# Closing rows of groups 29 and 30 shared among Vector, Scalar and Pool, with the TensorE tail reordered and the finishing counts renumbered

A Trainium2 kernel in raw Bass, reviewed for correctness before it was run.

## The reference

~~~python
import numpy as np
import jax
import jax.numpy as jnp
def _softmax(x, axis=-1):
    return jax.nn.softmax(x, axis=axis)
def _gelu(x):
    return jax.nn.gelu(x, approximate=True)
def _silu(x):
    return jax.nn.silu(x)
def _sigmoid(x):
    return jax.nn.sigmoid(x)
def _layernorm(x, axis=-1, eps=1e-05):
    m = jnp.mean(x, axis=axis, keepdims=True)
    v = jnp.var(x, axis=axis, keepdims=True)
    return (x - m) / jnp.sqrt(v + eps)
def _scatter_add(tgt, idx, src, axis=0):
    return tgt.at[idx].add(src)
def _segment_sum(src, seg, n):
    return jax.ops.segment_sum(src, seg, n)
kernel_name = 'mk_cond_resid_d1_seqx_r2_6301cc'
def setup_inputs(seed: int=0):
    np.random.seed(seed)
    _w = jnp.asarray
    def _rec_inputs():
        import jax
        import jax.numpy as jnp
        _rk = jax.random.key(seed)
        x = -0.0002928 + 1 * jax.random.normal(jax.random.fold_in(_rk, 1), (8, 512, 512), jnp.float32)
        _lenS = 512 - jax.random.randint(jax.random.fold_in(_rk, 7), (8,), 0, max(1, 512 // 4) + 1, jnp.int32)
        _lenS2 = 512 - jax.random.randint(jax.random.fold_in(_rk, 8), (8,), 0, max(1, 512 // 4) + 1, jnp.int32)
        cond_1024 = 0.0061147 + 1.02565 * jax.random.normal(jax.random.fold_in(_rk, 11), (8, 512), jnp.float32)
        return (x, cond_1024)
    x, cond_1024 = _rec_inputs()
    def _L0_cond_setup():
        import jax, jax.numpy as jnp
        import numpy as np
        D_MODEL = 512
        NUM_HEADS = 16
        HEAD_DIM = D_MODEL // NUM_HEADS
        def _split_heads(t):
            B, S, _ = t.shape
            return t.reshape(B, S, NUM_HEADS, HEAD_DIM).transpose(0, 2, 1, 3)
        key = jax.random.key(seed)
        ks = jax.random.split(key, 8)
        B, S = (4, 512)
        scale = 1.0 / np.sqrt(D_MODEL)
        return {'x': jax.random.normal(ks[0], (B, S, D_MODEL), jnp.float32), 'tokens': jax.random.normal(ks[1], (B, 1, D_MODEL), jnp.float32), 'Wq': jax.random.normal(ks[2], (D_MODEL, D_MODEL), jnp.float32) * scale, 'bq': jnp.zeros((D_MODEL,), jnp.float32), 'Wk': jax.random.normal(ks[3], (D_MODEL, D_MODEL), jnp.float32) * scale, 'bk': jnp.zeros((D_MODEL,), jnp.float32), 'Wv': jax.random.normal(ks[4], (D_MODEL, D_MODEL), jnp.float32) * scale, 'bv': jnp.zeros((D_MODEL,), jnp.float32)}
    _L0_cond_all = _L0_cond_setup()
    _L0_cond_in = {k: v for k, v in _L0_cond_all.items() if k in ('Wq', 'bq', 'Wk', 'bk', 'Wv', 'bv')}
    del _L0_cond_all
    return {'x': x, 'cond_1024': cond_1024, 'L0_cond_Wq': _L0_cond_in['Wq'], 'L0_cond_bq': _L0_cond_in['bq'], 'L0_cond_Wk': _L0_cond_in['Wk'], 'L0_cond_bk': _L0_cond_in['bk'], 'L0_cond_Wv': _L0_cond_in['Wv'], 'L0_cond_bv': _L0_cond_in['bv']}
def reference(x, cond_1024, L0_cond_Wq, L0_cond_bq, L0_cond_Wk, L0_cond_bk, L0_cond_Wv, L0_cond_bv):
    import jax
    import jax.numpy as jnp
    def _L0_cond_ref(x, tokens, Wq, bq, Wk, bk, Wv, bv):
        import jax, jax.numpy as jnp
        import numpy as np
        D_MODEL = 512
        NUM_HEADS = 16
        HEAD_DIM = D_MODEL // NUM_HEADS
        def _split_heads(t):
            B, S, _ = t.shape
            return t.reshape(B, S, NUM_HEADS, HEAD_DIM).transpose(0, 2, 1, 3)
        Q = _split_heads(x @ Wq.T + bq)
        K = _split_heads(x @ Wk.T + bk)
        V = _split_heads(x @ Wv.T + bv)
        tQ = _split_heads(tokens @ Wq.T + bq)
        tK = _split_heads(tokens @ Wk.T + bk)
        cQ = Q + tQ
        cK = K + tK
        scores = jnp.einsum('bhqd,bhkd->bhqk', cQ, cK) / jnp.sqrt(jnp.float32(HEAD_DIM))
        attn = jax.nn.softmax(scores, axis=-1)
        out = jnp.einsum('bhqk,bhkd->bhqd', attn, V)
        B, H, S, hd = out.shape
        return out.transpose(0, 2, 1, 3).reshape(B, S, D_MODEL)
    x = x + _L0_cond_ref(x, cond_1024[:, None, :], L0_cond_Wq, L0_cond_bq, L0_cond_Wk, L0_cond_bk, L0_cond_Wv, L0_cond_bv)
    return x
_drawn_inputs = setup_inputs
def setup_inputs(seed=0):
    import zlib
    import numpy as np
    out = dict(_drawn_inputs(seed))
    spreads = {'L0_cond_bq': (0.0, 0.38), 'L0_cond_bk': (0.0, 0.8), 'L0_cond_bv': (0.0, 0.1)}
    factors = {}
    for name, (base, spread) in spreads.items():
        noise = np.random.default_rng([zlib.crc32(name.encode()), seed]).standard_normal(out[name].shape)
        drawn = base * np.exp(spread * noise) if base else spread * noise
        out[name] = jnp.asarray(drawn.astype(out[name].dtype))
    for name, factor in factors.items():
        out[name] = (out[name] * factor).astype(out[name].dtype)
    return out
~~~

## The kernel before

This version passed the check below.

Parts that the change does not touch are left out, as marked.

~~~python
from contextlib import ExitStack
import concourse.bass as bass
from concourse import mybir
F32 = mybir.dt.float32
F32R = mybir.dt.float32r
ALU = mybir.AluOpType
ACT = mybir.ActivationFunctionType
AXX = mybir.AxisListType.X
P = 128
B, S, D = 8, 512, 512
H, HD = 16, 32
KC = D // P
G = B * KC
NSLOT = 3
NB = 2
SLOTS = 16
SCALE = float(HD) ** -0.5
FIN = 4
HALF = S // 2
WARM, V_AHEAD, Q_LO_BEHIND, OPENING = 4, 8, 22, 25
FIRST_ORDER = ((0, 0, 6), (1, 0, 3), (0, 6, 12), (1, 3, 12))
FIRST_MAXIMA = (0, 1, 1, 1, 2, 1, 1, 1, 1, 1, 1, 1, 1, 1, 1, 1)
MAX_LEAD = 9
FIRST_PROJ = (1, 2, 3, 3, 3, 3, 3, 2, 2, 2, 2, 2, 2, 2, 2, 2)
PROJ = (1, 1, 2, 2, 3, 3, 3, 3, 3, 3, 3, 2, 2, 2, 2, 1)
VALUES_AT, TOTALS_BEHIND = 1, 1
TURN_AT = 8
V_AT, X_COND_AT, X_AT, Q_HI_AT, K_HI_AT = 6, 2, 4, 10, 16
Q_LO_AT, K_LO_AT = 11, 17
FINISH_AT = (1, 1, 1, 1)
SUMS_AT = (4, 6)
BIAS_AT = 3
EARLY = 7
MAXIMA = ((1, 1, 1, 2, 1, 0, 2, 0, 1, 1, 1, 1, 2, 1, 0, 2),
# ... lines 35 to 39 left out
LATE = (("q", 28), ("k", 28), ("q", 29), ("k", 29), ("q", 30), ("k", 30), ("q", 31), ("k", 31),
        ("v", 28), ("v", 29), ("v", 30), ("v", 31))
LATE_PROJ = ((1, 0, 3, 4, 4, 3, 3, 3, 0, 4, 1, 2, 3, 1, 2, 4),
             (0, 0, 4, 0, 4, 4, 1, 5, 1, 3, 1, 3, 2, 1, 1, 1),
             (2, 1, 5, 2, 4, 3, 2, 4, 4, 0, 3, 3, 1, 2, 1, 1),
             (1, 0, 1, 1, 2, 1, 2, 2, 1, 1, 1, 1, 1, 1, 1, 1),
             (1, 1, 1, 1, 1, 0, 2, 1, 1, 1, 1, 1, 1, 1, 1, 1),
             (1, 1, 1, 0, 0, 0, 0, 0, 0, 0, 0, 0, 0, 0, 0, 0))
LATE_HI = ((4, 10), (15, 22), (31, 34), (39, 43))
LATE_LO = ((5, 13), (16, 24), (32, 34), (40, 47))
LATE_V = (50, 59, 72, 83)
VALUES_AT_END = ((29, 5), (30, 4), (30, 8), (30, 12), (31, 1), (31, 6), (31, 12))
END_TURN_AT = (5, 7)
END_BANKS = ((2, 5, 3), (2, 8, 4))
ALONE_29, ALONE_30 = (3,), (2, 3)
LAST_ORDER = (2, 0, 3)
def cond_attention(nc, xT, condT, wqT, wkT, wvT, biasT, outT):
    with ExitStack() as ctx:
        def sb(name, shape, dt=F32):
            return ctx.enter_context(nc.sbuf_tensor(name, shape, dt))
        def sem(name):
            return ctx.enter_context(nc.semaphore(name))
        Qs = sb("Qs", [P, NSLOT, 4, S], F32R)
        Ks = sb("Ks", [P, NSLOT, 4, S], F32R)
        Pt = sb("Pt", [P, KC, 4, S])
        A = sb("A", [P, 4, S])
        room = nc.sbuf_base
        sb("weights", [P, 6, KC, D])
        after = room + 4 * 4 * KC * D
        Wh = nc.alloc_sbuf_tensor_at("Wh", [P, 2, KC, D], F32R, offset=room)
# ... lines 70 to 77 left out
        V = sb("V", [P, 2, KC, D])
# ... lines 79 to 81 left out
        res = sb("res", [P, S])
        rr = sb("rr", [P, S])
        ot = sb("ot", [P, S])
        rc = sb("rc", [P, 16])
# ... lines 86 to 95 left out
        b2 = sb("b2", [P, 2, KC])
        vb = sb("vb", [P, KC, B])
        bank = [ctx.enter_context(nc.psum_tensor(f"bank{i}", [P, 512], F32)) for i in range(8)]
        MXB = bank[0:2]
        STB = bank[2:4]
        OB = bank[4:6]
        RB = bank[6:8]
# ... lines 103 to 110 left out
        d_res = sem("d_res")
        d_res_last = sem("d_res_last")
        d_out = sem("d_out")
        p_sel = sem("p_sel")
# ... lines 115 to 133 left out
        v_w = sem("v_w")
        v_x = sem("v_x")
        v_lo = sem("v_lo")
        v_mx = sem("v_mx")
        v_mt = sem("v_mt")
        v_mp = sem("v_mp")
        v_s = sem("v_s")
        v_f = sem("v_f")
        v_cs = sem("v_cs")
        v_mh = sem("v_mh")
        v_ml = sem("v_ml")
        a_rb = sem("a_rb")
        v_h = sem("v_h")
        p_h = sem("p_h")
        t_tc = sem("t_tc")
        t_vb = sem("t_vb")
        t_pj = sem("t_pj")
        t_vj = sem("t_vj")
        t_mx = sem("t_mx")
        t_st = sem("t_st")
        t_pv = sem("t_pv")
        t_l = sem("t_l")
        wdram = [wqT, wkT, wvT]
        wraw = [Pt[:, 0, :, :], Pt[:, 1, :, :], V[:, 1, :, :]]
        xraw = Pt[:, 3, :, :]
        turns = {}
        AHEAD = {("q", 1): STB[0], ("k", 1): STB[1]}
        def ring_bank(use):
            return AHEAD[use] if use in AHEAD else RB[turns[use] % NB]
        def freed(use):
            kind, g = use
# ... lines 165 to 179 left out
        def st_bank(u):
            i = st_bank_of[u]
            return STB[i] if i < 2 else v_bank() if i == 2 else MXB[1]
        def o_bank(g):
            return {G - 3: other_bank(), G - 2: OB[1], G - 1: OB[0]}[g] if g >= G - 3 else OB[g % 2]
        def sums_bank():
            return o_bank(G - 3)
        def hi_part(qk, g):
            return A[:, qk, :].bitcast(F32R) if g == 1 else hi[:, qk, :]
        def lo_part(qk, g):
            return A[:, 2 + qk, :].bitcast(F32R) if g == 1 else lo[:, qk, :]
        def parts_before(g):
            return {0: None, 1: None, 2: 0}.get(g, g - 1)
        def stack_home(g):
            if g < G - 4:
                return g % NSLOT, g // NSLOT + 1
            return (NSLOT, 1) if g == G - 4 else ((g - 4) % NSLOT, (g - 4) // NSLOT + 2)
        def stack_before(g):
            return g - NSLOT if g < G - 4 else g - 4
        def stack_landed(e, qk, g):
            home, n = stack_home(g)
            e.wait_ge(d_st[home][qk], 16 * (3 * n + (n - 1 if qk == 0 else 0)))
        def stacked(qk, g):
            home, _ = stack_home(g)
            return (Xh, Xl)[qk][:, 0, :, :] if home == NSLOT else (Qs, Ks)[qk][:, home, :, :]
        def maxima_at(t, n):
            return FIRST_MAXIMA[n] if t == 0 else 1 if t < G - EARLY else MAXIMA[t - (G - EARLY)][n] if t < G - 1 else 0
        def exponentials(g):
            return Pt2 if g in (G - 3, G - 1) else Pt
        def added_up(g):
            return {G - 4: V[:, 0, :, :], G - 3: A2[:, :, :], G - 1: V[:, 0, :, :]}.get(g, A[:, :, :])
        def alone_of(g):
            return {G - 3: ALONE_29, G - 2: ALONE_30}[g]
        def parts_before_end(g):
            return sum(len(alone_of(i)) + 1 for i in (G - 3, G - 2) if i <= g)
        def additions(g, kc):
            return 3 * g + kc - sum(len(alone_of(i)) for i in (G - 3, G - 2) if i < g)
        def res_rows(g):
            i = g - (G - 4)
            return (hi, lo)[i // 2][:, i % 2, :].bitcast(F32) if i >= 0 else res[:, :]
        def out_rows(g):
            return ends[:, g - (G - 4), :] if g >= G - 4 else ot[:, :]
        def st_unit(g, kc, j):
            return SLOTS * g + 4 * kc + j + 1
        def finished(g, i):
            return FIN * g + i
        def due(t, n, at, ahead, first=0):
            g = t - at // SLOTS + ahead
            return g if n == at % SLOTS and first <= g < G else None
        def projected(t, n, at, late_at):
            for g in (t + 3, t + 2):
                if 3 <= g < G - 4 and SLOTS * (g - 3) + at == SLOTS * t + n:
                    return g
            for g, slot in enumerate(late_at, G - 4):
                if SLOTS * (G - EARLY) + slot == SLOTS * t + n:
                    return g
            return None
        def tensor_program(e):
            order = []
            def take(use):
                if use in AHEAD:
                    return ring_bank(use)
                turns[use] = len(order)
                order.append(use)
                if len(order) > NB:
                    e.wait_ge(*freed(order[-1 - NB]))
                return ring_bank(use)
            def x_wait(b, kc):
                if b == 0:
                    e.wait_ge(v_x, kc + 1)
                else:
                    e.wait_ge(p_x, KC * (b - 1) + kc + 1)
            def project_qk(qk, g, n):
                b, c = divmod(g, KC)
                kc, i = divmod(n, 3)
                use = ("qk"[qk], g)
                if n == 0:
# ... lines 257 to 288 left out
            def condition_sum(bk):
                e.wait_ge(p_sel, 5)
                e.wait_ge(a_tc, 1)
                for c in range(KC):
                    for j in range(4):
                        m = e.matmul(bk[32 * j:32 * j + 32, 32 + c * B:32 + (c + 1) * B],
                                     rr[:, c * P + 32 * j:c * P + 32 * j + 32], sel[:, 0:B], start=True, stop=True)
                m.then_inc(t_vb, 1)
            def project_v(g, n):
                b, c = divmod(g, KC)
                kc, i = divmod(n, 3)
                use = ("v", g)
                if n == 0:
# ... lines 302 to 311 left out
            def project(kind, g, n):
                if kind == "v":
                    project_v(g, n)
                else:
                    project_qk("qk".index(kind), g, n)
            def maxima(u, total=None):
                g, m = divmod(u, SLOTS)
                qc, j = divmod(m, 4)
                q, k = stacked(0, g), stacked(1, g)
                if u >= 2:
                    e.wait_ge(v_mx, u - 1)
                if total is not None:
                    e.wait_ge(v_f, finished(total, 1))
                if m == 0:
                    stack_landed(e, 0, g)
# ... lines 327 to 334 left out
            def scores(g, n):
                kc, j = divmod(n, 4)
                q, k = stacked(0, g), stacked(1, g)
                if n == 0:
# ... lines 339 to 342 left out
                elif u < 2:
                    e.wait_ge(v_lo, 3 + u)
                elif st_bank_of[u] == 2:
                    e.wait_ge(a_v, G)
                else:
                    e.wait_ge(v_mx, SLOTS * G)
                e.matmul(st_bank(u)[:, :], k[:, j, kc * P:(kc + 1) * P], q[:, j, :],
                         start=True, stop=True).then_inc(t_st, 1)
            def values(g, chunks):
                b, c = divmod(g, KC)
                if 0 in chunks:
                    if g == G - 3:
                        e.wait_ge(v_ml, 1)
                    elif g >= G - 2:
                        e.wait_ge(v_f, finished(g - 3, FIN))
                    elif g >= 2:
                        e.wait_ge(v_f, finished(g - 2, FIN))
                if g == 1 and 0 in chunks:
                    e.wait_ge(v_vb, 1)
                for kc in chunks:
                    if c == 0:
                        e.wait_ge(a_v, KC * b + kc + 1)
                    e.wait_ge(a_e, st_unit(g, kc, 3))
                    for j in range(4):
                        h = 4 * c + j
                        m = e.matmul(o_bank(g)[32 * j:32 * j + 32, :], V[:, b % 2, kc, h * HD:(h + 1) * HD],
                                     exponentials(g)[:, kc, j, :], start=(kc == 0), stop=(kc == KC - 1))
                    m.then_inc(t_pv, 1)
            def totals(g, bk):
                e.wait_ge(v_s, 2 * (g + 1))
                for j in range(4):
# ... lines 374 to 376 left out
            def end_totals(g):
                e.wait_ge(v_mx, SLOTS * G)
                e.wait_ge(v_f, finished(g - 1, 1))
                totals(g, MXB[0])
            def chunk_totals(g):
                e.wait_ge(v_f, finished(g - 1, 1))
                e.wait_ge(v_cs, 2 * parts_before_end(g))
                first = parts_before_end(g - 1)
                for i in range(first, parts_before_end(g)):
                    for j in range(4):
                        m = e.matmul(MXB[0][32 * j:32 * j + 32, 0:16], sel[:, :], chunks_sums[:, i, j, :],
                                     start=(i == first), stop=(i == parts_before_end(g) - 1))
                m.then_inc(t_l, 1)
            def last_sums(parts):
                g = G - 1
                for kc in parts:
                    if kc == LAST_ORDER[0]:
                        e.wait_ge(v_f, finished(G - 3, FIN))
                    if kc == 0:
                        e.wait_ge(p_a, additions(G - 1, 1))
                    else:
                        e.wait_ge(a_e, st_unit(g, kc, 3))
                    for j in range(4):
                        m = e.matmul(sums_bank()[32 * j:32 * j + 32, :], ones[:, :],
                                     added_up(g)[:, j, :] if kc == 0 else exponentials(g)[:, kc, j, :],
                                     start=(kc == LAST_ORDER[0]), stop=(kc == LAST_ORDER[-1]))
                if LAST_ORDER[-1] in parts:
                    m.then_inc(t_l, 1)
            warm_up()
            for qk, n0, n1 in FIRST_ORDER:
                for n in range(n0, n1):
                    project_qk(qk, 0, n)
# ... lines 409 to 424 left out
            for t in range(G):
# ... lines 426 to 432 left out
                for n in range(SLOTS):
                    scores(t, n)
                    count = 0
                    if t < G - EARLY:
                        count = (PROJ if t else FIRST_PROJ)[n]
                    elif t < G - 1:
                        count = LATE_PROJ[t - (G - EARLY)][n]
                    todo = work[done:done + count]
                    done += len(todo)
                    for m in range(maxima_at(t, n)):
                        if m > 0:
# ... lines 444 to 467 left out
                    elif (t, n) == VALUES_AT_END[2]:
                        values(G - 3, (0, 1))
                    elif (t, n) == VALUES_AT_END[3]:
                        values(G - 3, (2,))
                        end_totals(G - 4)
                        values(G - 3, (3,))
                    elif (t, n) == VALUES_AT_END[4]:
                        values(G - 2, (0, 1))
                    elif (t, n) == VALUES_AT_END[5]:
                        values(G - 2, (2,))
                        chunk_totals(G - 3)
                        values(G - 2, (3,))
                    elif (t, n) == VALUES_AT_END[6]:
                        values(G - 1, (0, 1))
            last_sums(LAST_ORDER[:1])
            chunk_totals(G - 2)
            last_sums(LAST_ORDER[1:])
            values(G - 1, (2, 3))
        def scalar_program(e):
            def w_hi(qk, c):
                e.wait_ge(d_w[qk][c], 16)
                e.activation(Wh[:, qk, c, :], wraw[qk][:, c, :], ACT.Copy).then_inc(a_w, 1)
            def wv_hi(kc):
                e.wait_ge(d_w[2][kc], 16)
                e.activation(Wvh[:, kc, :], wraw[2][:, kc, :], ACT.Copy).then_inc(a_wv, 1)
            def x0_hi(kc):
                e.wait_ge(d_x0[kc], 16)
                e.activation(Xh[:, 0, kc, :], xraw[:, kc, :], ACT.Identity, bias=cond[:, kc, 0:1]).then_inc(a_x, 1)
            def x_cond(b, kc):
                n = KC * (b - 1) + kc
                x = xr[:, n % 2, :]
                e.wait_ge(d_x[n % 2], 16 * (n // 2 + 1))
                e.activation(x, x, ACT.Identity, bias=cond[:, kc, b:b + 1]).then_inc(a_xc, 1)
            def x_hi(b, kc):
                n = KC * (b - 1) + kc
# ... lines 503 to 507 left out
            def copy_part():
                e.wait_ge(t_tc, 1)
                e.activation(rr[:, :], OB[1][:, :], ACT.Copy).then_inc(a_tc, 1)
            def qk_hi(qk, g):
                b, c = divmod(g, KC)
                e.wait_ge(t_pj, 2 * g + qk + 1)
                if qk == 0 and g == 0:
                    e.wait_ge(v_b2, 1)
                if (before := parts_before(g)) is not None:
                    stack_landed(e, qk, before)
                e.activation(hi_part(qk, g), ring_bank(("qk"[qk], g))[:, :], ACT.Identity,
                             bias=b2[:, qk, c:c + 1]).then_inc(a_hi, 1)
            def v_copy(g):
                b, c = divmod(g, KC)
                e.wait_ge(t_vj, g + 1)
                if b >= 2 and c == 0:
                    e.wait_ge(t_pv, KC * KC * (b - 1))
                e.activation(V[:, b % 2, c, :], ring_bank(("v", g))[:, :], ACT.Copy).then_inc(a_v, 1)
            def exps(g, n):
                kc, j = divmod(n, 4)
                u = SLOTS * g + n
                if n == 0 and g == G - 3:
                    e.wait_ge(t_pj, 2 * G)
                elif j == 0 and g >= 1 and g != G - 3:
                    before = g - 1 if g < G - 3 else g - 2
                    e.wait_ge(t_pv, KC * before + kc + 1)
                    if before == G - 3 and kc in ALONE_29:
                        e.wait_ge(v_cs, 2)
                    else:
                        e.wait_ge(p_a, additions(before, max(kc, 1)))
                if g == 0 and j == 3 and kc < 2:
                    e.wait_ge(p_w, KC + 3 + kc)
                e.wait_ge(t_st, u + 1)
                e.activation(exponentials(g)[:, kc, j, :], st_bank(u)[:, :], ACT.Exp, scale=SCALE).then_inc(a_e, 1)
            e.dma_start(cond[:, :, :], condT).then_inc(d_c, 16)
            e.wait_ge(v_c, 1)
            e.activation(rc[:, :], res[:, 0:16], ACT.Copy)
            e.wait_ge(d_c, 16)
            x0_hi(0)
            w_hi(0, 0)
            x0_hi(1)
            w_hi(1, 0)
            x0_hi(2)
            x0_hi(3)
            w_hi(0, 1)
            qk_hi(0, 0)
            w_hi(1, 1)
            wv_hi(0)
            qk_hi(1, 0)
# ... lines 557 to 568 left out
            w_hi(0, 3)
            w_hi(1, 3)
            v_copy(2)
            x_cond(1, 2)
            x_hi(1, 2)
            qk_hi(0, 2)
            e.wait_ge(v_mt, 1)
            rows = stacked(0, 0)[96:98, :, :].rearrange("h j (q a i) -> h (j q) a i", a=4, i=32)
            for a in (2, 3):
                e.dma_start(rows[:, :, a, :].bitcast(F32), mt[32 * a:32 * a + 32, 0, :]).then_inc(d_mr[0], 16)
            qk_hi(1, 2)
            for t in range(G):
                for n in range(SLOTS):
                    exps(t, n)
                    if (g := projected(t, n, V_AT, LATE_V)) is not None:
                        v_copy(g)
                    if (g := due(t, n, X_COND_AT, 3, 3)) is not None and g + KC < G:
                        x_cond(g // KC + 1, g % KC)
                    if (g := due(t, n, X_AT, 3, 3)) is not None and g + KC < G:
                        x_hi(g // KC + 1, g % KC)
                    if (g := projected(t, n, Q_HI_AT, [at[0] for at in LATE_HI])) is not None:
                        qk_hi(0, g)
                    if (g := projected(t, n, K_HI_AT, [at[1] for at in LATE_HI])) is not None:
                        qk_hi(1, g)
            g = G - 1
            b, c = divmod(g, KC)
            half = res_rows(g)[:, 0:HALF]
            e.wait_ge(d_res_last, 64)
            e.activation(half, half, ACT.Identity, bias=vb[:, c, b:b + 1]).then_inc(a_rb, 1)
            e.wait_ge(p_h, 1)
            e.dma_start(outT[b, c * P:(c + 1) * P, 0:HALF], out_rows(g)[:, 0:HALF]).then_inc(d_out, 16)
        def vector_program(e):
            def w_lo(qk, c):
                e.wait_ge(a_w, 2 * c + qk + 1)
                e.tensor_tensor(Wl[:, qk, c, :], wraw[qk][:, c, :], Wh[:, qk, c, :].bitcast(F32),
                                ALU.subtract).then_inc(v_w, 1)
            def x0_lo(kc):
                e.wait_ge(a_x, kc + 1)
                e.scalar_tensor_tensor(Xl[:, 0, kc, :], xraw[:, kc, :], cond[:, kc, 0:1], Xh[:, 0, kc, :].bitcast(F32),
                                       ALU.add, ALU.subtract).then_inc(v_x, 1)
            def no_maxima(sl):
                e.memset(Qs[96:128, sl, :, :].bitcast(F32), 0.0).then_inc(v_z, 1)
            def value_bias(bk):
                e.wait_ge(t_vb, 1)
                e.tensor_tensor(vb[:, :, :], bqk[:, 2, :].unsqueeze(2).to_broadcast([P, KC, B]),
                                bk[:, 32:32 + KC * B].rearrange("p (c b) -> p c b", b=B), ALU.subtract).then_inc(v_vb, 1)
            def qk_lo(qk, g):
                b, c = divmod(g, KC)
                if qk == 0 and g == 0:
                    e.wait_ge(v_b2, 1)
                e.wait_ge(a_hi, 2 * g + qk + 1)
                if (before := parts_before(g)) is not None:
                    stack_landed(e, qk, before)
                e.scalar_tensor_tensor(lo_part(qk, g), ring_bank(("qk"[qk], g))[:, :], b2[:, qk, c:c + 1],
                                       hi_part(qk, g).bitcast(F32), ALU.add, ALU.subtract).then_inc(v_lo, 1)
            def row_maxima(u):
                g, m = divmod(u, SLOTS)
                qc, j = divmod(m, 4)
                if m == 0 and g >= 2:
                    e.wait_ge(p_ml, g - 1)
# ... lines 629 to 641 left out
            def maxima_turned(g):
                if g < G - 1:
                    e.wait_ge(p_ml, g + 1)
                else:
                    e.wait_ge(v_ml, 1)
                if g >= 2:
                    e.wait_ge(d_mr[g % 2], 64 * (g // 2))
                e.transpose(mt[:, g % 2, :], mx[:, g % 2, :].bitcast(F32)).then_inc(v_mt, 1)
            def key_sums(g, i):
                if i == 0:
                    e.wait_ge(p_a, additions(g, 3))
                    if g >= 2:
                        e.wait_ge(t_l, g - 1)
                e.tensor_reduce(part_sums[:, g % 2, 2 * i:2 * i + 2, :].rearrange("p j n -> p (j n)"),
                                added_up(g)[:, 2 * i:2 * i + 2, :].rearrange("p j (n i) -> p (j n) i", i=32), AXX, ALU.add,
                                apply_transpose=True).then_inc(v_s, 1)
            def sums_inverted(g, bk):
                e.wait_ge(t_l, g + 1)
                if g >= 1:
                    e.wait_ge(v_f, finished(g - 1, FIN))
                e.reciprocal(rc[:, :], bk[:, 0:16]).then_inc(v_f, 1)
            def last_sums_inverted():
                g = G - 1
                e.wait_ge(t_l, g + 1)
                e.wait_ge(v_f, finished(g - 1, FIN))
                e.transpose(rr[:, :], sums_bank()[:, :]).then_inc(v_s, 1)
                e.wait_ge(v_s, 2 * (G - 3) + 1)
                e.reciprocal(rc[:, :], rr[:, :].rearrange("p (n i) -> p n i", i=32)[:, :, 0]).then_inc(v_f, 1)
            def chunk_sums(g, n):
                alone = alone_of(g)
                i = parts_before_end(g - 1) + n
                if n < len(alone):
                    e.wait_ge(a_e, st_unit(g, alone[n], 3))
                    of = exponentials(g)[:, alone[n], :, :]
                else:
                    e.wait_ge(p_a, additions(g, 3 - len(alone)))
                    of = added_up(g)
                for h in (0, 2):
                    e.tensor_reduce(chunks_sums[:, i, h:h + 2, :].rearrange("p j n -> p (j n)"),
                                    of[:, h:h + 2, :].rearrange("p j (n i) -> p (j n) i", i=32), AXX, ALU.add,
                                    apply_transpose=True).then_inc(v_cs, 1)
            def inverse_turned(g):
                e.wait_ge(v_f, finished(g, 1))
                e.transpose(rr[:, :].rearrange("p (n i) -> p n i", i=32),
                            rc[:, :].unsqueeze(2).to_broadcast([P, 16, 32])).then_inc(v_f, 1)
            def normalised(g):
                O = o_bank(g)
                e.wait_ge(v_f, finished(g, 2))
                e.wait_ge(t_pv, KC * (g + 1))
                e.tensor_tensor(O[:, :], O[:, :], rr[:, :], ALU.mult).then_inc(v_f, 1)
            def added(g):
                O = o_bank(g)
                b, c = divmod(g, KC)
                e.wait_ge(v_f, finished(g, 3))
                if g == 0:
                    e.wait_ge(v_vb, 1)
                if g < G - 4:
                    e.wait_ge(d_res, 16 * (g + 1))
                else:
                    e.wait_ge(d_res_last, 64)
                if 1 <= g < G - 4:
                    e.wait_ge(d_out, 16 * g)
                e.scalar_tensor_tensor(out_rows(g), O[:, :], vb[:, c, b:b + 1], res_rows(g),
                                       ALU.add, ALU.add).then_inc(v_f, 1)
            def last_finished():
                g = G - 1
                O, out = o_bank(g), out_rows(g)
                b, c = divmod(g, KC)
                e.wait_ge(v_f, finished(g, 2))
                e.wait_ge(t_pv, KC * (g + 1))
                e.tensor_tensor(out[:, 0:HALF], O[:, 0:HALF], rr[:, 0:HALF], ALU.mult).then_inc(v_h, 1)
                e.tensor_tensor(O[:, HALF:S], O[:, HALF:S], rr[:, HALF:S], ALU.mult).then_inc(v_f, 1)
                e.wait_ge(v_f, finished(g, 3))
                e.wait_ge(d_res_last, 64)
                e.scalar_tensor_tensor(out[:, HALF:S], O[:, HALF:S], vb[:, c, b:b + 1], res_rows(g)[:, HALF:S],
                                       ALU.add, ALU.add).then_inc(v_f, 1)
            def finish(g, bk):
                sums_inverted(g, bk)
                inverse_turned(g)
                normalised(g)
                added(g)
            e.memset(res[:, 0:256], 0.0).then_inc(v_c, 1)
            e.memset(cT[:, :, :], 0.0).then_inc(v_c, 1)
            e.memset(ones[:, :], 1.0).then_inc(v_c, 1)
            no_maxima(0)
            e.wait_ge(d_c, 16)
            x0_lo(0)
            w_lo(0, 0)
            x0_lo(1)
            w_lo(1, 0)
            x0_lo(2)
            x0_lo(3)
            e.wait_ge(d_b, 16)
            e.tensor_tensor(b2[:, :, :], bqk[:, 0:2, :], bqk[:, 0:2, :], ALU.add).then_inc(v_b2, 1)
            w_lo(0, 1)
            qk_lo(0, 0)
# ... lines 738 to 751 left out
            for t in range(G - 1):
                for n in range(SLOTS):
                    if (t, n) == (1, BIAS_AT):
                        value_bias(OB[1])
                    for _ in range(maxima_at(t, n)):
                        row_maxima(u)
                        u += 1
                    if t < G - 2 and (g := due(t, n, TURN_AT if t < G - 4 else END_TURN_AT[t - (G - 4)], 1, 1)) is not None:
                        maxima_turned(g)
                    if (g := projected(t, n, Q_LO_AT, [at[0] for at in LATE_LO])) is not None:
                        qk_lo(0, g)
                    if t < G - 3 and (g := due(t, n, FINISH_AT[0], -2)) is not None:
                        sums_inverted(g, MXB[u % 2])
                    if t < G - 3 and (g := due(t, n, FINISH_AT[1], -2)) is not None:
                        inverse_turned(g)
                    if t < G - 3 and (g := due(t, n, FINISH_AT[2], -2)) is not None:
                        normalised(g)
                    if t < G - 3 and (g := due(t, n, FINISH_AT[3], -2)) is not None:
                        added(g)
                    if (g := projected(t, n, K_LO_AT, [at[1] for at in LATE_LO])) is not None:
                        qk_lo(1, g)
                    if (t, n) == VALUES_AT_END[0]:
                        finish(G - 5, MXB[u % 2])
                    if t < G - 3 and (g := due(t, n, SUMS_AT[0], -1)) is not None:
                        key_sums(g, 0)
                    if t < G - 3 and (g := due(t, n, SUMS_AT[1], -1)) is not None:
                        key_sums(g, 1)
            last_parts()
# ... lines 780 to 793 left out
        def pool_program(e):
# ... lines 795 to 804 left out
            def parts(g):
# ... lines 806 to 810 left out
                e.tensor_tensor(mx[:, g % 2, 16:32], mf[:, g % 2, :], mx[:, g % 2, 0:16].bitcast(F32),
                                ALU.subtract).then_inc(p_ml, 1)
            def add(g, kc):
                if kc == 1 and g == 0:
                    for qk in (0, 1):
                        e.wait_ge(d_st[1][qk], 16 * 3)
                if kc == 1 and g == G - 4:
                    e.wait_ge(t_pv, KC * (G - KC))
                elif kc == 1 and g == G - 3:
                    e.wait_ge(t_vj, G)
                elif kc == 1 and g == G - 2:
                    e.wait_ge(v_s, 2 * (G - 4))
                elif kc == 1 and g == G - 1:
                    e.wait_ge(v_s, 2 * (G - 3))
                elif kc == 1 and g >= 1:
                    e.wait_ge(v_s, 2 * g)
                if kc > 1:
                    e.wait_ge(p_a, additions(g, kc - 1))
                e.wait_ge(a_e, st_unit(g, kc, 3))
                sums, ex = added_up(g), exponentials(g)
                e.tensor_tensor(sums, ex[:, 0, :, :] if kc == 1 else sums, ex[:, kc, :, :], ALU.add).then_inc(p_a, 1)
            e.memset(sel[:, :], 0.0).then_inc(p_sel, 1)
            for j in range(4):
                e.wait_ge(p_sel, j + 1)
                e.affine_select(out=sel[:, :], in_=sel[:, :], compare_op=ALU.not_equal, fill=1.0, base=-32 * j,
                                pattern=[[-1, 32]], channel_multiplier=1).then_inc(p_sel, 1)
            e.wait_ge(p_sel, 5)
            for sl in range(NSLOT):
                e.memset(Ks[96:128, sl, :, :].bitcast(F32), -1.0).then_inc(p_ks, 1)
            e.wait_ge(p_ks, NSLOT)
            e.wait_ge(d_c, 16)
            e.wait_ge(v_c, 2)
            e.tensor_copy(cT[:, :, 0:B], cond[:, :, :]).then_inc(p_cT, 1)
            for kc in range(KC):
                e.wait_ge(a_wv, kc + 1)
                e.tensor_tensor(Wvl[:, kc, :], wraw[2][:, kc, :], Wvh[:, kc, :].bitcast(F32),
# ... lines 847 to 853 left out
            for t in range(G - 3):
                if t >= 1:
                    add(t - 1, 3)
                b, kc = divmod(t + 3, KC)
                if b + 1 < B:
                    x_lo(b + 1, kc)
                parts(t + 1)
                add(t, 1)
                add(t, 2)
            parts(G - 2)
            add(G - 4, 3)
            add(G - 3, 1)
            add(G - 3, 2)
            add(G - 2, 1)
            add(G - 1, 1)
            half = out_rows(G - 1)[:, 0:HALF]
            e.wait_ge(a_rb, 1)
            e.wait_ge(v_h, 1)
            e.tensor_tensor(half, half, res_rows(G - 1)[:, 0:HALF], ALU.add).then_inc(p_h, 1)
        def sync_program(e):
            def w(i, n):
                e.dma_start(wraw[i][:, n, :], wdram[i][n]).then_inc(d_w[i][n], 16)
            def load_x0(kc):
                e.dma_start(xraw[:, kc, :], xT[0, kc * P:(kc + 1) * P, :]).then_inc(d_x0[kc], 16)
            def stack(qk, g):
                sl, _ = stack_home(g)
                dst = stacked(qk, g)
                if g >= NSLOT and g != G - 4 and qk == 0:
                    e.wait_ge(t_st, SLOTS * (stack_before(g) + 1))
                if g >= NSLOT and g != G - 4 and qk == 0:
                    e.dma_start(dst[96:98, :, :].bitcast(F32),
# ... lines 885 to 893 left out
            def maxima_rows(g):
                if g >= NSLOT and g != G - 4:
                    e.wait_ge(t_st, SLOTS * (stack_before(g) + 1))
                e.wait_ge(v_mt, g + 1)
                rows = stacked(0, g)[96:98, :, :].rearrange("h j (q a i) -> h (j q) a i", a=4, i=32)
                for a in range(4 if g > 0 else 2):
                    e.dma_start(rows[:, :, a, :].bitcast(F32),
                                mt[32 * a:32 * a + 32, g % 2, :]).then_inc(d_mr[g % 2], 16)
            def load_x(b, kc):
                n = KC * (b - 1) + kc
                if n >= 2:
                    e.wait_ge(p_x, n - 1)
                e.dma_start(xr[:, n % 2, :], xT[b, kc * P:(kc + 1) * P, :]).then_inc(d_x[n % 2], 16)
            def load_res(g):
                b, c = divmod(g, KC)
                if g >= G - 4:
                    for qk in (0, 1):
                        stack_landed(e, qk, G - 1)
                elif g >= 1:
                    e.wait_ge(v_f, finished(g - 1, FIN))
                e.dma_start(res_rows(g), xT[b, c * P:(c + 1) * P, :]).then_inc(d_res if g < G - 4 else d_res_last, 16)
            def store(g):
                b, c = divmod(g, KC)
                e.wait_ge(v_f, finished(g, FIN))
                e.dma_start(outT[b, c * P:(c + 1) * P, :], out_rows(g)).then_inc(d_out, 16)
            load_x0(0)
            w(0, 0)
            load_x0(1)
            w(1, 0)
            load_x0(2)
            load_x0(3)
            e.dma_start(bqk[:, :, :], biasT).then_inc(d_b, 16)
            w(0, 1)
            w(1, 1)
            for n in range(KC):
                w(2, n)
            stack(0, 0)
            stack(1, 0)
# ... lines 932 to 944 left out
            for t in range(G - 3):
                b, kc = divmod(t + 3, KC)
                if b + 1 < B and t >= 1:
                    load_x(b + 1, kc)
# ... lines 949 to 963 left out
                    if t > G - EARLY:
                        stack(1, t + 3)
                maxima_rows(t + 1)
                if t == G - EARLY:
                    stack(1, t + 3)
            load_res(G - 5)
            maxima_rows(G - 2)
            for g in range(G - 4, G):
                load_res(g)
            maxima_rows(G - 1)
            for g in range(G - 5, G - 1):
                store(g)
            g = G - 1
            b, c = divmod(g, KC)
            e.wait_ge(v_f, finished(g, FIN))
            e.dma_start(outT[b, c * P:(c + 1) * P, HALF:S], out_rows(g)[:, HALF:S]).then_inc(d_out, 16)
            e.wait_ge(d_out, 16 * (G + 1))
        block = ctx.enter_context(nc.Block())
        @block.tensor
        def _(e):
            tensor_program(e)
        @block.scalar
        def _(e):
            scalar_program(e)
        @block.vector
        def _(e):
            vector_program(e)
        @block.gpsimd
        def _(e):
# ... lines 993 to 996 left out
def kernel(x, cond_1024, L0_cond_Wq, L0_cond_bq, L0_cond_Wk, L0_cond_bk, L0_cond_Wv, L0_cond_bv):
    import numpy as np
    import concourse.bacc as bacc
    from concourse.bass_utils import run_bass_kernel_spmd
    def rows(a):
        return np.ascontiguousarray(np.asarray(a))
    def heads_inner(a):
# ... lines 1004 to 1008 left out
    arrays = {
        "xT": rows(np.asarray(x).transpose(0, 2, 1)),
        "condT": rows(np.asarray(cond_1024).T.reshape(KC, P, B).transpose(1, 0, 2)),
        "wqT": rows(chunks(heads_inner(L0_cond_Wq).T)),
        "wkT": rows(chunks(heads_inner(L0_cond_Wk).T)),
        "wvT": rows(np.asarray(L0_cond_Wv).T.reshape(KC, P, D)),
        "biasT": rows(np.stack([np.asarray(v).reshape(KC, P).T for v in biases], axis=1)),
    }
    nc = bacc.Bacc("TRN2", target_bir_lowering=False, num_devices=1)
    args = [nc.dram_tensor(n, a.shape, mybir.dt.from_np(a.dtype), kind="ExternalInput").ap()
            for n, a in arrays.items()]
    out = nc.dram_tensor("outT", (B, D, S), F32, kind="ExternalOutput").ap()
# ... lines 1021 to 1024 left out
~~~

## The change

The change shortens Vector's tail. For groups 29 and 30, Vector only multiplies the output bank by the inverse sums and writes the product straight to the output rows. Scalar adds the value bias into the residual rows beforehand, and Pool adds the two and signals `p_o` for the store. `finished` and the new `ended` renumber `v_f` for the two missing increments, and TensorE sums the last group's exponentials in one uninterrupted run before it turns to group 30's totals.

~~~diff
--- before.py
+++ after.py
@@ -51,8 +51,10 @@
 VALUES_AT_END = ((29, 5), (30, 4), (30, 8), (30, 12), (31, 1), (31, 6), (31, 12))
 END_TURN_AT = (5, 7)
 END_BANKS = ((2, 5, 3), (2, 8, 4))
 ALONE_29, ALONE_30 = (3,), (2, 3)
+BY_POOL = (29, 30)
+ROW_BIAS_AT = ((30, 13), (31, 4))
 LAST_ORDER = (2, 0, 3)
 def cond_attention(nc, xT, condT, wqT, wkT, wvT, biasT, outT):
     with ExitStack() as ctx:
         def sb(name, shape, dt=F32):
@@ -144,8 +146,9 @@
         v_ml = sem("v_ml")
         a_rb = sem("a_rb")
         v_h = sem("v_h")
         p_h = sem("p_h")
+        p_o = sem("p_o")
         t_tc = sem("t_tc")
         t_vb = sem("t_vb")
         t_pj = sem("t_pj")
         t_vj = sem("t_vj")
@@ -221,9 +224,11 @@
             return ends[:, g - (G - 4), :] if g >= G - 4 else ot[:, :]
         def st_unit(g, kc, j):
             return SLOTS * g + 4 * kc + j + 1
         def finished(g, i):
-            return FIN * g + i
+            return FIN * g + i - sum(1 for late in BY_POOL if late < g)
+        def ended(g):
+            return finished(g, FIN - 1 if g in BY_POOL else FIN)
         def due(t, n, at, ahead, first=0):
             g = t - at // SLOTS + ahead
             return g if n == at % SLOTS and first <= g < G else None
         def projected(t, n, at, late_at):
@@ -353,11 +358,11 @@
                 if 0 in chunks:
                     if g == G - 3:
                         e.wait_ge(v_ml, 1)
                     elif g >= G - 2:
-                        e.wait_ge(v_f, finished(g - 3, FIN))
+                        e.wait_ge(v_f, ended(g - 3))
                     elif g >= 2:
-                        e.wait_ge(v_f, finished(g - 2, FIN))
+                        e.wait_ge(v_f, ended(g - 2))
                 if g == 1 and 0 in chunks:
                     e.wait_ge(v_vb, 1)
                 for kc in chunks:
                     if c == 0:
@@ -390,9 +395,9 @@
             def last_sums(parts):
                 g = G - 1
                 for kc in parts:
                     if kc == LAST_ORDER[0]:
-                        e.wait_ge(v_f, finished(G - 3, FIN))
+                        e.wait_ge(v_f, finished(G - 3, 3))
                     if kc == 0:
                         e.wait_ge(p_a, additions(G - 1, 1))
                     else:
                         e.wait_ge(a_e, st_unit(g, kc, 3))
@@ -478,11 +483,10 @@
                         chunk_totals(G - 3)
                         values(G - 2, (3,))
                     elif (t, n) == VALUES_AT_END[6]:
                         values(G - 1, (0, 1))
-            last_sums(LAST_ORDER[:1])
+            last_sums(LAST_ORDER)
             chunk_totals(G - 2)
-            last_sums(LAST_ORDER[1:])
             values(G - 1, (2, 3))
         def scalar_program(e):
             def w_hi(qk, c):
                 e.wait_ge(d_w[qk][c], 16)
@@ -538,8 +542,12 @@
                 if g == 0 and j == 3 and kc < 2:
                     e.wait_ge(p_w, KC + 3 + kc)
                 e.wait_ge(t_st, u + 1)
                 e.activation(exponentials(g)[:, kc, j, :], st_bank(u)[:, :], ACT.Exp, scale=SCALE).then_inc(a_e, 1)
+            def row_bias(g, rows):
+                b, c = divmod(g, KC)
+                e.wait_ge(d_res_last, 64)
+                e.activation(rows, rows, ACT.Identity, bias=vb[:, c, b:b + 1]).then_inc(a_rb, 1)
             e.dma_start(cond[:, :, :], condT).then_inc(d_c, 16)
             e.wait_ge(v_c, 1)
             e.activation(rc[:, :], res[:, 0:16], ACT.Copy)
             e.wait_ge(d_c, 16)
@@ -579,8 +587,11 @@
             qk_hi(1, 2)
             for t in range(G):
                 for n in range(SLOTS):
                     exps(t, n)
+                    for g, at in zip(BY_POOL, ROW_BIAS_AT):
+                        if (t, n) == at:
+                            row_bias(g, res_rows(g))
                     if (g := projected(t, n, V_AT, LATE_V)) is not None:
                         v_copy(g)
                     if (g := due(t, n, X_COND_AT, 3, 3)) is not None and g + KC < G:
                         x_cond(g // KC + 1, g % KC)
@@ -591,11 +602,9 @@
                     if (g := projected(t, n, K_HI_AT, [at[1] for at in LATE_HI])) is not None:
                         qk_hi(1, g)
             g = G - 1
             b, c = divmod(g, KC)
-            half = res_rows(g)[:, 0:HALF]
-            e.wait_ge(d_res_last, 64)
-            e.activation(half, half, ACT.Identity, bias=vb[:, c, b:b + 1]).then_inc(a_rb, 1)
+            row_bias(g, res_rows(g)[:, 0:HALF])
             e.wait_ge(p_h, 1)
             e.dma_start(outT[b, c * P:(c + 1) * P, 0:HALF], out_rows(g)[:, 0:HALF]).then_inc(d_out, 16)
         def vector_program(e):
             def w_lo(qk, c):
@@ -657,14 +666,14 @@
                                 apply_transpose=True).then_inc(v_s, 1)
             def sums_inverted(g, bk):
                 e.wait_ge(t_l, g + 1)
                 if g >= 1:
-                    e.wait_ge(v_f, finished(g - 1, FIN))
+                    e.wait_ge(v_f, ended(g - 1))
                 e.reciprocal(rc[:, :], bk[:, 0:16]).then_inc(v_f, 1)
             def last_sums_inverted():
                 g = G - 1
                 e.wait_ge(t_l, g + 1)
-                e.wait_ge(v_f, finished(g - 1, FIN))
+                e.wait_ge(v_f, ended(g - 1))
                 e.transpose(rr[:, :], sums_bank()[:, :]).then_inc(v_s, 1)
                 e.wait_ge(v_s, 2 * (G - 3) + 1)
                 e.reciprocal(rc[:, :], rr[:, :].rearrange("p (n i) -> p n i", i=32)[:, :, 0]).then_inc(v_f, 1)
             def chunk_sums(g, n):
@@ -687,9 +696,9 @@
             def normalised(g):
                 O = o_bank(g)
                 e.wait_ge(v_f, finished(g, 2))
                 e.wait_ge(t_pv, KC * (g + 1))
-                e.tensor_tensor(O[:, :], O[:, :], rr[:, :], ALU.mult).then_inc(v_f, 1)
+                e.tensor_tensor(out_rows(g) if g in BY_POOL else O[:, :], O[:, :], rr[:, :], ALU.mult).then_inc(v_f, 1)
             def added(g):
                 O = o_bank(g)
                 b, c = divmod(g, KC)
                 e.wait_ge(v_f, finished(g, 3))
@@ -718,9 +727,10 @@
             def finish(g, bk):
                 sums_inverted(g, bk)
                 inverse_turned(g)
                 normalised(g)
-                added(g)
+                if g not in BY_POOL:
+                    added(g)
             e.memset(res[:, 0:256], 0.0).then_inc(v_c, 1)
             e.memset(cT[:, :, :], 0.0).then_inc(v_c, 1)
             e.memset(ones[:, :], 1.0).then_inc(v_c, 1)
             no_maxima(0)
@@ -828,8 +838,12 @@
                     e.wait_ge(p_a, additions(g, kc - 1))
                 e.wait_ge(a_e, st_unit(g, kc, 3))
                 sums, ex = added_up(g), exponentials(g)
                 e.tensor_tensor(sums, ex[:, 0, :, :] if kc == 1 else sums, ex[:, kc, :, :], ALU.add).then_inc(p_a, 1)
+            def add_rows(g):
+                e.wait_ge(a_rb, BY_POOL.index(g) + 1)
+                e.wait_ge(v_f, finished(g, 3))
+                e.tensor_tensor(out_rows(g), out_rows(g), res_rows(g), ALU.add).then_inc(p_o, 1)
             e.memset(sel[:, :], 0.0).then_inc(p_sel, 1)
             for j in range(4):
                 e.wait_ge(p_sel, j + 1)
                 e.affine_select(out=sel[:, :], in_=sel[:, :], compare_op=ALU.not_equal, fill=1.0, base=-32 * j,
@@ -864,11 +878,13 @@
             add(G - 4, 3)
             add(G - 3, 1)
             add(G - 3, 2)
             add(G - 2, 1)
+            add_rows(G - 3)
             add(G - 1, 1)
+            add_rows(G - 2)
             half = out_rows(G - 1)[:, 0:HALF]
-            e.wait_ge(a_rb, 1)
+            e.wait_ge(a_rb, len(BY_POOL) + 1)
             e.wait_ge(v_h, 1)
             e.tensor_tensor(half, half, res_rows(G - 1)[:, 0:HALF], ALU.add).then_inc(p_h, 1)
         def sync_program(e):
             def w(i, n):
@@ -909,13 +925,16 @@
                 if g >= G - 4:
                     for qk in (0, 1):
                         stack_landed(e, qk, G - 1)
                 elif g >= 1:
-                    e.wait_ge(v_f, finished(g - 1, FIN))
+                    e.wait_ge(v_f, ended(g - 1))
                 e.dma_start(res_rows(g), xT[b, c * P:(c + 1) * P, :]).then_inc(d_res if g < G - 4 else d_res_last, 16)
             def store(g):
                 b, c = divmod(g, KC)
-                e.wait_ge(v_f, finished(g, FIN))
+                if g in BY_POOL:
+                    e.wait_ge(p_o, BY_POOL.index(g) + 1)
+                else:
+                    e.wait_ge(v_f, ended(g))
                 e.dma_start(outT[b, c * P:(c + 1) * P, :], out_rows(g)).then_inc(d_out, 16)
             load_x0(0)
             w(0, 0)
             load_x0(1)
@@ -974,9 +993,9 @@
             for g in range(G - 5, G - 1):
                 store(g)
             g = G - 1
             b, c = divmod(g, KC)
-            e.wait_ge(v_f, finished(g, FIN))
+            e.wait_ge(v_f, ended(g))
             e.dma_start(outT[b, c * P:(c + 1) * P, HALF:S], out_rows(g)[:, HALF:S]).then_inc(d_out, 16)
             e.wait_ge(d_out, 16 * (G + 1))
         block = ctx.enter_context(nc.Block())
         @block.tensor
~~~

## The check

The check is the build for the chip, then a run in the instruction-level simulator with its race detector on. The run must end, and the outputs must be finite and agree with the reference within bounds. The ways it can end:

A. it passes
B. a data race: two accesses to the same memory (SBUF, PSUM or DRAM) that nothing orders, a PSUM bank conflict among them
C. a semaphore race: a wait that different increments can meet, or an increment or clear that is not ordered with a wait and can change what the wait sees
D. deadlock or hang: instructions wait on each other for ever, whether the build finds the cycle, the simulator stops, or the run times out
E. NaN or inf turns up in an output or on the way
F. wrong values: finite, but they differ from the reference by more than the check allows
G. a read of memory that was never written or still holds another tile's data, or an access out of bounds
H. the build refuses the kernel: no space, an operand or instruction that the hardware rules do not allow, or a check of the builder such as low-precision accumulation
I. the chip stops the program with an error

## The review, before the run

Numbers used: G = 32, KC = 4, `BY_POOL` = groups 29 and 30.

**`v_f` counts.** Groups 0 to 28 give 4 increments each, so 116. Group 29 gives 3, reaching 119 = `finished(29, 3)` = `ended(29)`. Group 30 reaches 122 = `ended(30)`. Group 31 gives 123, 124, 125 and 126, and `finished(31, 4)` = 124 + 4 - 2 = 126. Every shown wait agrees.

**`rr` and `rc` reuse.** `sums_inverted(30)` waits for `ended(29)`, so `normalised(29)` has already read `rr`. Safe.

**Output banks.** `last_sums` reuses the bank of group 29 after `finished(G - 3, 3)`. `normalised(29)` is now the last reader of that bank, because Pool works on SBUF rows only. `values(31)` waits for `ended(28)` = 116, the last reader of `OB[0]`. Safe.

**Residual and output rows.**
- `row_bias` waits for `d_res_last` 64 and works in place. `a_rb` then takes values 1, 2 and 3, from one engine in order.
- `add_rows` waits for the matching `a_rb` value and for `finished(g, 3)`.
- `store` waits for `p_o` 1 and 2. `d_out` still totals 33 × 16.
- `normalised(29)` no longer has its own wait on `d_res_last`. `added(28)`, earlier on Vector, already held it.

**Deadlock.**
- `load_res(28..31)` needs the stacks of group 31, whose parts are made in trip 27. Scalar's wait at (30, 13) can therefore be met.
- Pool's `add_rows(29)` stands before `add(31, 1)`. It needs `normalised(29)`, which needs `chunk_totals(29)` and `values(29)`; TensorE issues both by (31, 6).
- `p_a` reaches 87 + 2 + 1 + 1 = 91 = `additions(31, 1)`.
- No cycle found.

**Engines and dtypes.** Pool's new operands are all in SBUF, and the residual rows are viewed as F32. Safe.

**`t_l`, the doubtful place.** This semaphore is a running count, and its readers assume that group g supplies increment g + 1. `sums_inverted` has `e.wait_ge(t_l, g + 1)`, and `last_sums_inverted` has the same line.

Before the change, TensorE ran `last_sums(LAST_ORDER[:1])`, which does not increment because `LAST_ORDER[-1]` is 3 and the part was 2. `chunk_totals(30)` then made `t_l` 31, and `last_sums(LAST_ORDER[1:])` made it 32.

Now `last_sums(LAST_ORDER)` runs first. It contains part 3, so `if LAST_ORDER[-1] in parts: m.then_inc(t_l, 1)` fires and raises `t_l` from 30 to 31. `chunk_totals(G - 2)` makes it 32 afterwards. The two increments have changed places and neither wait was changed.

`sums_inverted(30)` waits for 31. That value now means that the last group's sums are complete, and says nothing of group 30's totals. The wait is followed by `e.reciprocal(rc[:, :], bk[:, 0:16])`. By the pattern of `finish`, the bank there is `MXB[0]`, which `chunk_totals(30)` writes through `MXB[0][32 * j:32 * j + 32, 0:16]`.

The other wait in `sums_inverted(30)`, `ended(29)`, concerns Vector's own earlier work. `chunk_totals(30)` waits only for `finished(29, 1)` and `v_cs`. Neither side is held behind the other.

After the last matmul of `last_sums`, TensorE goes straight into the totals' small matmuls while the same increment releases Vector. A TensorE write and a VectorE read then meet in one bank and the same partitions. The Trainium skill's page "PSUM — Partial Sum Buffer" says that such an overlap is not arbitrated and raises a collision error.

Were the read to win, it would find group 29's totals: finite numbers, but wrong for group 30. The race detector should object before any comparison of values. All `t_l` increments come from TensorE in order, so the wait itself is not ambiguous; the unordered pair is the bank access.

The Vector tail after `last_parts()` is not shown, but it is unchanged. `last_sums_inverted` waits for `ended(30)`, so group 30's reciprocal must come before it, and no later wait can cover this read.

Least trust: the order of `last_sums(LAST_ORDER)` and `chunk_totals(G - 2)` against `t_l`.

Chances: A 6%, B 82%, C 4%, D 3%, E 0.5%, F 3%, G 0.5%, H 0.5%, I 0.5%.

Forecast: B

## The result

The version failed with a data race.

~~~text
PsumBankConflict: PSUM bank conflict (core 0): DVE READ(bank0) and the earlier PE WRITE(bank0) both use PSUM bank 0, partitions 0-31, and nothing orders them: the earlier instruction is PE instruction #2849 and engine DVE is only synchronized with PE instructions through #2840. Two engines may not access one 2048-byte PSUM bank within the same 32-partition quadrant at the same time, reads included and whether or not their bytes overlap (here partitions 0-31 on PE and 0-127 on DVE): the bank is one single-ported RAM per partition and the hardware does not arbitrate. On trn2 the NEFF runs to completion and NRT reports TRAINIUM_NC_ERROR_TYPE_PSUM_COLLISION (NRT_EXEC_COMPLETED_WITH_ERR, code 1004), a colliding read can return corrupted data and a colliding Activation or DVE write is mostly dropped; measured for every pairing of a PE write, an Activation read or write and a DVE read or write in one block, clean across quadrants and across banks. Order the two with a semaphore wait, or put them on different banks. (neuron-cc's scheduler fences such pairs, in a pass concourse does not run; Tile serializes the accesses to each PSUM bank.)
Prior Instruction I-4504 :  PE Matmult out=[dt.float32@bank0_set:[[512, 32], [1, 16]]] in=[dt.float32@chunks_sums_set+256:[[320, 128], [1, 16]], dt.float32@sel_set:[[32, 128], [1, 32]]] start_tensor_calc=False stop_tensor_calc=True tile_size=(128, 32) tile_position=(0, 0) 
Current Instruction I-8078 : DVE Reciprocal wait:S[v_f]>=119 out=[dt.float32@rc_set:[[16, 128], [1, 16]]] in=[dt.float32@bank0_set:[[512, 128], [1, 16]]]  update:S[v_f]++1
~~~

## The repair

A later version passed the same check. Against the failing version:

~~~diff
--- before.py
+++ after.py
@@ -48,19 +48,19 @@
 LATE_HI = ((4, 10), (15, 22), (31, 34), (39, 43))
 LATE_LO = ((5, 13), (16, 24), (32, 34), (40, 47))
 LATE_V = (50, 59, 72, 83)
 VALUES_AT_END = ((29, 5), (30, 4), (30, 8), (30, 12), (31, 1), (31, 6), (31, 12))
 END_TURN_AT = (5, 7)
 END_BANKS = ((2, 5, 3), (2, 8, 4))
 ALONE_29, ALONE_30 = (3,), (2, 3)
 BY_POOL = (29, 30)
 ROW_BIAS_AT = ((30, 13), (31, 4))
-LAST_ORDER = (2, 0, 3)
+LAST_ORDER = (2, 3, 0)
 def cond_attention(nc, xT, condT, wqT, wkT, wvT, biasT, outT):
     with ExitStack() as ctx:
         def sb(name, shape, dt=F32):
             return ctx.enter_context(nc.sbuf_tensor(name, shape, dt))
         def sem(name):
             return ctx.enter_context(nc.semaphore(name))
         Qs = sb("Qs", [P, NSLOT, 4, S], F32R)
         Ks = sb("Ks", [P, NSLOT, 4, S], F32R)
         Pt = sb("Pt", [P, KC, 4, S])
@@ -478,20 +478,21 @@
                         values(G - 3, (3,))
                     elif (t, n) == VALUES_AT_END[4]:
                         values(G - 2, (0, 1))
                     elif (t, n) == VALUES_AT_END[5]:
                         values(G - 2, (2,))
                         chunk_totals(G - 3)
                         values(G - 2, (3,))
                     elif (t, n) == VALUES_AT_END[6]:
                         values(G - 1, (0, 1))
-            last_sums(LAST_ORDER)
+            last_sums(LAST_ORDER[:2])
             chunk_totals(G - 2)
+            last_sums(LAST_ORDER[2:])
             values(G - 1, (2, 3))
         def scalar_program(e):
             def w_hi(qk, c):
                 e.wait_ge(d_w[qk][c], 16)
                 e.activation(Wh[:, qk, c, :], wraw[qk][:, c, :], ACT.Copy).then_inc(a_w, 1)
             def wv_hi(kc):
                 e.wait_ge(d_w[2][kc], 16)
                 e.activation(Wvh[:, kc, :], wraw[2][:, kc, :], ACT.Copy).then_inc(a_wv, 1)
             def x0_hi(kc):
@@ -873,20 +874,20 @@
                     x_lo(b + 1, kc)
                 parts(t + 1)
                 add(t, 1)
                 add(t, 2)
             parts(G - 2)
             add(G - 4, 3)
             add(G - 3, 1)
             add(G - 3, 2)
             add(G - 2, 1)
+            add(G - 1, 1)
             add_rows(G - 3)
-            add(G - 1, 1)
             add_rows(G - 2)
             half = out_rows(G - 1)[:, 0:HALF]
             e.wait_ge(a_rb, len(BY_POOL) + 1)
             e.wait_ge(v_h, 1)
             e.tensor_tensor(half, half, res_rows(G - 1)[:, 0:HALF], ALU.add).then_inc(p_h, 1)
         def sync_program(e):
             def w(i, n):
                 e.dma_start(wraw[i][:, n, :], wdram[i][n]).then_inc(d_w[i][n], 16)
             def load_x0(kc):
~~~

## Which parts matter

Each of these was run through the same check:

- only the part of the repair at lines 57 to 57 (from `LAST_ORDER = (2, 0, 3)`) of the failing version: failed with a data race, as before
- only the part of the repair at lines 487 to 489 (from `last_sums(LAST_ORDER)`) of the failing version: passed the check
- only the part of the repair at lines 882 to 883 (from `add_rows(G - 3)`) of the failing version: failed with a data race, as before

## Why

**The fault.** `t_l` is a running count that is read by position. `sums_inverted` waits with `e.wait_ge(t_l, g + 1)`, so group 30's reciprocal needs 31 and takes the 31st increment to mean that group 30's totals are in the bank. The change replaced a split call with `last_sums(LAST_ORDER)`, placed in front of `chunk_totals(G - 2)`.

**The arithmetic.** Before the change, `last_sums(LAST_ORDER[:1])` handled part 2 only. `LAST_ORDER[-1]` was 3, so no increment was issued. `chunk_totals(30)` then made `t_l` 31, and the remaining parts of `last_sums` made it 32.

After the change, the whole of `LAST_ORDER` is in the first call. `if LAST_ORDER[-1] in parts: m.then_inc(t_l, 1)` fires there and makes 31. `chunk_totals(30)` makes 32. The totals are the same and the meanings are exchanged.

**How the message comes about.** The current instruction is a `Reciprocal` with `wait:S[v_f]>=119`. That is `ended(29)` = 4 × 29 + 3, so it is `sums_inverted(30)`. It reads `bank0`, which is `MXB[0]`.

The prior instruction is a matmul from `chunks_sums_set+256`. The partition step of 320 gives five parts of 64 elements, so offset 256 is part 4 with j = 0. `chunk_totals(30)` covers parts 2 to 4, four matmuls each, so this is its ninth matmul and its last write to partitions 0-31.

The message says that DVE is synchronized with PE only through #2840, while the write is #2849. If no other PE instruction is numbered between them, #2841 is the first matmul of `chunk_totals(30)` and #2840 is the last one of `last_sums`. That last one carries the early increment. The wait on `ended(29)` concerns Vector's own work and adds no order with PE.

**The repair.** The runs of parts decide it. The TensorE part alone passed: `last_sums(LAST_ORDER[:2])`, then `chunk_totals(G - 2)`, then `last_sums(LAST_ORDER[2:])`. With the order still (2, 0, 3), the first call holds parts 2 and 0 and issues no increment. `chunk_totals(30)` makes 31, and part 3 makes 32. The wait for 31 again covers every matmul of group 30's totals, because TensorE issues and completes matmuls in program order. This is a cure, since the missing order is restored.

The change to `LAST_ORDER = (2, 3, 0)` alone still failed. With one undivided call, whichever part stands last is in that call, so the increment still comes too soon. Moving `add(G - 1, 1)` in front of `add_rows(G - 3)` on Pool alone also failed, and touches neither `t_l` nor the bank. Neither is needed to pass.

Once the order is (2, 3, 0), those two edits agree with each other: part 0, the one that waits for Pool, comes last, and Pool makes that sum earlier. No run here measures whether this gains time.

**Not settled.** Simply exchanging the whole `last_sums(LAST_ORDER)` with `chunk_totals(G - 2)` would also restore the counts (not run). The check stopped at the first conflict, so the failing version's output values are unknown.

## On a chip

It would do harm on a chip if the two accesses overlap: the Trainium skill's page "PSUM — Partial Sum Buffer" says such a pair on one bank and quadrant is not arbitrated, ends in status 1004 and can give the reader wrong data, and the tool message says the same. If the reciprocal ran wholly before the totals, then, as far as the printed code shows, it would invert what `chunk_totals(29)` left in the bank, so group 30's rows would be scaled wrongly without any error. Which of these, if either, the chip's timing would give was not run.

## The review in hindsight

The review was right, in letter and in cause. The deciding step was to evaluate `if LAST_ORDER[-1] in parts` for both the old and the new argument of `last_sums`, and to follow `t_l` from 30 to 32: "The two increments have changed places and neither wait was changed." It then named the bank that the early release exposes, and checked that the other wait, `ended(29)`, could not supply the order. It also said why this is not a semaphore race: all `t_l` increments come from one engine in order.

The message confirmed the bank, which the review had taken from "the pattern of `finish`" because the calls are left out.

One sentence is inexact. "`normalised(29)` no longer has its own wait on `d_res_last`" speaks of a wait that `normalised` never had; it stood in `added`, which is no longer called for group 29. The conclusion drawn from it does not bear on the fault.

## What to carry to other kernels

When a change reorders producers on one engine that share a counting semaphore, write down which event supplies each value before and after, and compare that with what each waiter assumes. An equal final count and a single incrementing engine do not show that a wait still covers the right write. Look closely at increments under a condition on an argument, such as `if LAST_ORDER[-1] in parts`, because merging two calls can move the increment past other work even when the work inside is the same.
